# A change to a kernel

A Trainium2 kernel in Tile for eight cores. Each change is traced through the code before it is run; then its result is given, and at the end why.

## The inputs

From the reference program:

~~~python
kernel_name = 'mk_decoder_postln_d1_seqx_r4_31ab53'
~~~

The reference program's inputs, by name, type and shape, before any split over the cores:

~~~text
x: bfloat16 [4, 512, 512]
ctx_2048: bfloat16 [4, 512, 512]
L0_attn_ln_g: bfloat16 [512]
L0_attn_ln_b: bfloat16 [512]
L0_attn_Wq: bfloat16 [512, 512]
L0_attn_bq: bfloat16 [512]
L0_attn_Wk: bfloat16 [512, 512]
L0_attn_bk: bfloat16 [512]
L0_attn_Wv: bfloat16 [512, 512]
L0_attn_bv: bfloat16 [512]
L0_attn_Wo: bfloat16 [512, 512]
L0_attn_bo: bfloat16 [512]
L0_ffn_router_weight: bfloat16 [512, 64]
L0_ffn_gate_proj: bfloat16 [64, 512, 192]
L0_ffn_up_proj: bfloat16 [64, 512, 192]
L0_ffn_down_proj: bfloat16 [64, 192, 512]
~~~

## The kernel

This version passes the check below.

~~~python
import numpy as np
import concourse.bass as bass
import concourse.tile as tile
from concourse import mybir
BF = mybir.dt.bfloat16
F16 = mybir.dt.float16
F32 = mybir.dt.float32
I32 = mybir.dt.int32
U32 = mybir.dt.uint32
ALU = mybir.AluOpType
AF = mybir.ActivationFunctionType
AX = mybir.AxisListType.X
GROUPS = [list(range(8))]
NEG = -1.0e9
SCALE = 1.0 / float(np.sqrt(32.0))
def input_shard_spec():
    b = ("core_a", "core_b")
    e = ("core_a", "core_b", "hbm")
    return {
        "x": (b, None, None),
        "ctx_2048": (b, None, None),
        "L0_ffn_gate_proj": (e, None, None),
        "L0_ffn_up_proj": (e, None, None),
        "L0_ffn_down_proj": (e, None, None),
    }
def _consts():
    p = np.arange(128)
    ident = np.eye(128)
    tri = np.where(p[None, :] <= p[:, None], 0.0, NEG)
    ustrict = (p[:, None] < p[None, :]) * 1.0
    ones = np.ones((128, 128))
    cb = np.concatenate([ident, tri, ustrict, ones], axis=1)
    iotas = np.tile(np.repeat(np.arange(16.0), 8), 16)[None, :].repeat(128, 0)
    rowp1 = np.zeros((128, 16, 8))
    for bb in range(4):
        for blk in range(4):
            a = 0 if blk < 2 else 1
            h = {0: 0, 1: 1, 2: 1, 3: 0}[blk]
            rowp1[:, bb * 4 + blk, :] = (a * 1024 + (2 * bb + h) * 128 + p + 1)[:, None]
    rmat = ((p[:, None] // 8) % 8 == p[None, :] // 16) * 1.0
    emask = np.zeros((128, 8, 2))
    emask[p, p % 8, p // 64] = 1.0
    lomask = (np.arange(16)[None, :] == (p % 16)[:, None]) * 1.0
    ch = np.concatenate([iotas, rowp1.reshape(128, 128), rmat, emask.reshape(128, -1), lomask], axis=1)
    trash = np.tile(2049.0 + p[:, None] + 128.0 * np.arange(2)[None, :], (1, 8))
    return cb.astype(np.float32), ch.astype(np.float32), trash.astype(np.float32)
def kernel(tc, ins, outs):
    nc = tc.nc
    out = outs[0]
    cb_np, ch_np, trash_np = _consts()
    aux = np.zeros((8, 3, 16, 768), np.float32)
    aux[:, 0, :, 256:768] = 1.0
    aux[:, 1, :, 384:512] = 1.0
    aux[:, 2, :, 640:768] = 1.0
    for c in range(8):
        aux[c, 1, :, 0:128] = NEG if c % 2 == 0 else 0.0
        aux[c, 2, :, 128:256] = 0.0 if c % 2 == 0 else NEG
    import ml_dtypes
    cb_d = nc.inline_tensor(cb_np, name="cst_b")
    ch_d = nc.inline_tensor(ch_np, name="cst_h")
    tr_d = nc.inline_tensor(trash_np, name="cst_t")
    ax_d = nc.inline_tensor(aux.astype(ml_dtypes.bfloat16), name="cst_a")
    import contextlib
    with contextlib.ExitStack() as es:
        W = es.enter_context(tc.sbuf_pool(name="w", bufs=1))
        wk = es.enter_context(tc.sbuf_pool(name="wk", bufs=2))
        es_at = contextlib.ExitStack()
        AT = es_at.enter_context(tc.sbuf_pool(name="at", bufs=1))
        ps = es.enter_context(tc.psum_pool(name="ps", bufs=1))
        def pa(name, shape=(128, 512), dt=F32):
            return ps.tile(list(shape), dt, tag="a", bufs=3, name=name)
        def pb(name, shape=(128, 512), dt=F32):
            return ps.tile(list(shape), dt, tag="b", bufs=3, name=name)
        def py(name):
            return ps.tile([128, 512], F32, tag="y", bufs=1, name=name)
        om = ps.tile([128, 512], F32, tag="o", bufs=1, name="om")
        EV = mybir.EngineType
        es_m = contextlib.ExitStack()
        es_m.enter_context(tc.manual_schedule(engines={EV.PE}))
        es_e = contextlib.ExitStack()
        es_e.enter_context(tc.manual_schedule(engines={EV.DVE, EV.Activation, EV.Pool, EV.SP}))
        wu = W.tile([128, 512], BF, name="wu")
        nc.vector.memset(wu[:], 0.0)
        half = W.tile([128, 4], F32, name="half")
        nc.vector.memset(half[:], -0.5)
        pid = nc.sync.partition_id()
        pidg = nc.gpsimd.partition_id()
        h = pid % 2
        blk = [h * 128, (1 - h) * 128, (3 - h) * 128, (2 + h) * 128]
        xk = AT.tile([128, 4, 512], BF, name="xk")
        for i in range(4):
            xd = nc.sync.dma_start(out=xk[:, i, :], in_=ins["x"][0, bass.ds(blk[i], 128), :])
        id32 = W.tile([128, 128], F32, name="id32")
        nc.scalar.dma_start(out=id32[:], in_=cb_d[:, 0:128])
        gb = W.tile([128, 2, 4], BF, name="gb")
        nc.scalar.dma_start(out=gb[:, 0, :], in_=ins["L0_attn_ln_g"][:].rearrange("(p k) -> p k", k=4))
        nc.scalar.dma_start(out=gb[:, 1, :], in_=ins["L0_attn_ln_b"][:].rearrange("(p k) -> p k", k=4))
        def wload(name, eng, pat="(p k) n -> p k n"):
            t = AT.tile([128, 4, 512], BF, tag=name, name=name)
            kw = {"k": 4} if "(p k)" in pat else {"m": 4}
            eng.dma_start(out=t[:], in_=ins[name][:, :].rearrange(pat, **kw))
            return t
        st1 = AT.tile([128, 16, 768], BF, name="st1")
        st2 = AT.tile([128, 16, 768], BF, name="st2")
        st2f = st2[:].rearrange("p h t -> p (h t)").bitcast(F32)
        cb = W.tile([128, 512], BF, name="cb")
        nc.gpsimd.dma_start(out=cb[:], in_=cb_d[:, :])
        ident, tri, ustr, ones = (cb[:, 128 * i:128 * (i + 1)] for i in range(4))
        st1f = st1[:].rearrange("p h t -> p (h t)").bitcast(F32)
        nc.gpsimd.memset(st1f[96:128, 0:2048], 0.0)
        brow = AT.tile([12, 128], BF, name="brow")
        for i, n in enumerate(("bq", "bk", "bv")):
            nc.sync.dma_start(out=brow[4 * i:4 * i + 4, :], in_=ins["L0_attn_" + n][:].rearrange("(m p) -> m p", m=4))
        wv = wload("L0_attn_Wv", nc.sync)
        wo = wload("L0_attn_Wo", nc.sync, "(m p) n -> p m n")
        borow = AT.tile([1, 512], BF, name="borow")
        nc.sync.dma_start(out=borow[:], in_=ins["L0_attn_bo"][:].rearrange("(o n) -> o n", o=1))
        ctx = AT.tile([128, 4, 512], BF, name="ctx")
        for i in range(4):
            nc.sync.dma_start(out=ctx[:, i, :], in_=ins["ctx_2048"][0, bass.ds(blk[i], 128), :])
        gbf = W.tile([128, 2, 4], F32, name="gbf")
        vh = AT.tile([128, 4, 16, 33], BF, name="vh")
        vl = AT.tile([128, 4, 16, 33], BF, name="vl")
        v2 = AT.tile([128, 4, 16, 33], BF, name="v2")
        pg = nc.dram_tensor("pg", [2304, 512], BF)
        xg = nc.dram_tensor("xg", [2048, 512], BF)
        def warm(n):
            for _ in range(n):
                nc.tensor.matmul(om[:, 392:512], wu[:, 0:128], wu[:, 0:120], start=True, stop=True)
        def ln_rs(mv):
            rs = wk.tile([128, 1], F32, tag="rs", bufs=8, name="rs")
            nc.gpsimd.tensor_scalar_add(rs[:], mv[:, 1:2], 1e-5)
            nc.gpsimd.tensor_tensor(rs[:], rs[:], half[:, 0:1], ALU.pow)
            return rs
        def ln_stats(y):
            st = wk.tile([128, 6], F32, tag="st", bufs=4, name="st")
            nc.vector.bn_stats(st[:], y)
            mv = wk.tile([128, 2], F32, tag="mv", bufs=8, name="mv")
            nc.vector.bn_aggr(mv[:], st[:])
            return mv, ln_rs(mv)
        def ln_apply(dst, y, mv, rs):
            nc.vector.tensor_scalar(dst, y, mv[:, 0:1], rs[:, 0:1], ALU.subtract, ALU.mult)
        warm(70)
        xn = AT.tile([128, 4, 512], F32, tag="A", name="xn")
        mv4 = wk.tile([128, 4, 2], F32, bufs=1, name="mv4")
        rs4 = wk.tile([128, 4], F32, bufs=1, name="rs4")
        nb4 = wk.tile([128, 4], F32, bufs=1, name="nb4")
        def stats4(i):
            st = wk.tile([128, 6], F32, tag="st", bufs=4, name="st")
            nc.vector.bn_stats(st[:], xk[:, i, :])
            nc.vector.bn_aggr(mv4[:, i, :], st[:])
        def rs_nb(i, n):
            r = rs4[:, i:i + n]
            nc.gpsimd.tensor_scalar_add(r, mv4[:, i:i + n, 1], 1e-5)
            nc.gpsimd.tensor_tensor(r, r, half[:, 0:n], ALU.pow)
        def nb_xn(i, n):
            nc.vector.scalar_tensor_tensor(nb4[:, i:i + n], mv4[:, i:i + n, 0], -1.0, rs4[:, i:i + n], ALU.mult, ALU.mult)
            for j in range(i, i + n):
                nc.scalar.activation(out=xn[:, j, :], in_=xk[:, j, :], func=AF.Identity, scale=rs4[:, j:j + 1], bias=nb4[:, j:j + 1])
        stats4(0)
        rs_nb(0, 1)
        stats4(1)
        nb_xn(0, 1)
        stats4(2)
        wkk = wload("L0_attn_Wk", nc.scalar)
        rs_nb(1, 2)
        stats4(3)
        rs_nb(3, 1)
        nb_xn(1, 2)
        wq = wload("L0_attn_Wq", nc.scalar)
        nb_xn(3, 1)
        nc.vector.tensor_copy(gbf[:], gb[:])
        bps = pa("bps", [128, 12], BF)
        nc.tensor.transpose(bps[:], brow[:], ident[0:12, 0:12])
        bcol = W.tile([128, 12], F32, name="bcol")
        nc.vector.tensor_copy(bcol[:], bps[:])
        cbp = om[:, 0:12]
        def bias(i, w_):
            for m in range(4):
                for k in range(4):
                    nc.tensor.matmul(cbp[:, 4 * i + m:4 * i + m + 1], w_[:, k, 128 * m:128 * (m + 1)], gb[:, 1, k:k + 1], start=(k == 0), stop=(k == 3))
        bias(2, wv)
        bv2 = W.tile([128, 2, 4], BF, name="bv2")
        nc.vector.tensor_tensor(bcol[:, 8:12], bcol[:, 8:12], cbp[:, 8:12], ALU.add)
        nc.vector.tensor_copy(bv2[:, 0, :], bcol[:, 8:12])
        nc.vector.tensor_tensor(bv2[:, 1, :], bcol[:, 8:12], bv2[:, 0, :], ALU.subtract)
        cps = ps.tile([128, 512], F32, tag="y", bufs=1, name="cps")
        def crow(ms):
            for m in ms:
                for f in range(2):
                    nc.tensor.matmul(cps[:], bv2[:, f, m:m + 1].to_broadcast([128, 128]), wo[:, m, :], start=(m == 0 and f == 0), stop=False)
            if 3 in ms:
                nc.tensor.matmul(cps[:], cb[0:1, 384:512], borow[:], start=False, stop=True)
        xh = AT.tile([128, 4, 512], BF, tag="B", name="xh")
        xl = AT.tile([128, 4, 512], BF, tag="C", name="xl")
        for k in range(4):
            tp = pa("tpx")
            for i in range(4):
                nc.tensor.transpose(tp[:, 128 * i:128 * (i + 1)], xn[:, i, k::4], id32[:])
            if k > 0:
                crow([[0, 1], [2], [3]][k - 1])
            nc.scalar.activation(out=xh[:, k, :], in_=tp[:], func=AF.Identity, scale=gbf[:, 0, k:k + 1])
            nc.vector.scalar_tensor_tensor(xl[:, k, :], tp[:], gbf[:, 0, k:k + 1], xh[:, k, :], ALU.mult, ALU.subtract)
        bias(0, wq)
        bias(1, wkk)
        nc.vector.tensor_tensor(bcol[:, 0:8], bcol[:, 0:8], cbp[:, 0:8], ALU.add)
        wr = W.tile([128, 4, 64], BF, name="wr")
        nc.scalar.dma_start(out=wr[:], in_=ins["L0_ffn_router_weight"][:, :].rearrange("(p k) n -> p k n", k=4))
        nc.gpsimd.memset(st1f[96:128, 2048:6144], 0.0)
        nc.gpsimd.dma_start(out=st1[96:99, :, :], in_=ax_d[bass.ds(pidg, 1), :, :, :].rearrange("o r h q -> (o r) h q"))
        nc.gpsimd.memset(vh[:, :, :, 32:33], 1.0)
        nc.gpsimd.memset(vl[:, :, :, 32:33], 0.0)
        dn = [AT.tile([128, 4, 768], BF, tag=f"D{i}", name=f"dn{i}") for i in range(3)]
        def own(t, k):
            return t[:, k, :].rearrange("p (a o t) -> p a o t", a=2, o=2)[:, :, 0, :]
        st1v = st1[:].rearrange("p (m r) t -> p m r t", r=4)
        for mp in range(2):
            ms = slice(2 * mp, 2 * mp + 2)
            for m in (2 * mp, 2 * mp + 1):
                kp, qp = pa("kp"), pb("qp")
                cols = slice(128 * m, 128 * (m + 1))
                for k in range(4):
                    nc.tensor.matmul(kp[:], wkk[:, k, cols], xh[:, k, :], start=(k == 0), stop=False)
                    nc.tensor.matmul(kp[:], wkk[:, k, cols], xl[:, k, :], start=False, stop=(k == 3))
                for k in range(4):
                    qo = qp[:, 0:256].rearrange("p (a t) -> p a t", a=2)
                    nc.tensor.matmul(qo, wq[:, k, cols], own(xh, k), start=(k == 0), stop=False)
                    nc.tensor.matmul(qo, wq[:, k, cols], own(xl, k), start=False, stop=(k == 3))
                nc.scalar.activation(out=dn[0][:, m, 256:768], in_=kp[:], func=AF.Identity, bias=bcol[:, 4 + m:5 + m])
                nc.vector.scalar_tensor_tensor(dn[1][:, m, 256:768], kp[:], bcol[:, 4 + m:5 + m], dn[0][:, m, 256:768], ALU.add, ALU.subtract)
                nc.gpsimd.tensor_copy(dn[2][:, m, 256:768], dn[0][:, m, 256:768])
                nc.scalar.activation(out=dn[0][:, m, 0:256], in_=qp[:, 0:256], func=AF.Identity, bias=bcol[:, m:m + 1])
                nc.vector.scalar_tensor_tensor(dn[2][:, m, 0:256], qp[:, 0:256], bcol[:, m:m + 1], dn[0][:, m, 0:256], ALU.add, ALU.subtract)
                nc.gpsimd.tensor_copy(dn[1][:, m, 0:256], dn[0][:, m, 0:256])
            for b3 in range(3):
                for r in range(4):
                    eng = (nc.sync, nc.gpsimd, nc.sync)[b3]
                    eng.dma_start(out=st1v[32 * b3:32 * b3 + 32, ms, r, :], in_=dn[b3][32 * r:32 * r + 32, ms, :])
        nc.gpsimd.memset(st2f[64:128, :], 0.0)
        nc.gpsimd.dma_start(out=st2[64:67, :, :], in_=ax_d[bass.ds(pidg, 1), :, :, :].rearrange("o r h q -> (o r) h q"))
        cT = AT.tile([128, 4, 512], BF, tag="D1", name="cT")
        st2v = st2[:].rearrange("p (m r) t -> p m r t", r=4)
        cdone = []
        def ctxt(m):
            tp = pb("tpc", [128, 512], BF)
            for i in range(4):
                nc.tensor.transpose(tp[:, 128 * i:128 * (i + 1)], ctx[:, i, 128 * m:128 * (m + 1)], ident)
            nc.scalar.copy(cT[:, m, :], tp[:])
            cdone.append(m)
            if len(cdone) == 4:
                for r in range(4):
                    for row in (0, 32):
                        nc.gpsimd.dma_start(out=st2v[row:row + 32, :, r, 256:768], in_=cT[32 * r:32 * r + 32, :, :])
        vps = {}
        def vproj(i, half_):
            if half_ == 0:
                vps[i] = pb("vp")
            vp = vps[i]
            for k in (0, 1) if half_ == 0 else (2, 3):
                nc.tensor.matmul(vp[:], xh[:, k, 128 * i:128 * (i + 1)], wv[:, k, :], start=(k == 0), stop=False)
                nc.tensor.matmul(vp[:], xl[:, k, 128 * i:128 * (i + 1)], wv[:, k, :], start=False, stop=(k == 3))
            if half_ == 1:
                vp3 = vp[:].rearrange("p (h d) -> p h d", h=16)
                nc.scalar.copy(vh[:, i, :, 0:32], vp3)
                nc.vector.tensor_tensor(vl[:, i, :, 0:32], vp3, vh[:, i, :, 0:32], ALU.subtract)
        nc.gpsimd.memset(v2[:, :, :, 32:33], 1.0)
        for i in range(4):
            nc.gpsimd.tensor_copy(v2[:, i, :, 0:32], ctx[:, i, :].rearrange("p (h d) -> p h d", h=16))
        gw = W.tile([128, 8, 4, 192], BF, name="gw")
        uw = W.tile([128, 8, 4, 192], BF, name="uw")
        d0 = W.tile([128, 8, 512], BF, name="d0")
        d1 = W.tile([128, 8, 512], BF, name="d1")
        gu1 = W.tile([128, 8, 4, 128], BF, name="gu1")
        ch = W.tile([128, 2336], F16, name="ch")
        trash = W.tile([128, 16], F32, name="trash")
        nc.gpsimd.dma_start(out=ch[:], in_=ch_d[:, :])
        nc.gpsimd.dma_start(out=trash[:], in_=tr_d[:, :])
        def g_load(q):
            e2 = slice(2 * q, 2 * q + 2)
            nc.sync.dma_start(out=gw[:, e2], in_=ins["L0_ffn_gate_proj"][e2, :, :].rearrange("e (p k) n -> p e k n", k=4))
            nc.gpsimd.tensor_copy(gu1[:, e2, :, 0:64], gw[:, e2, :, 128:192])
        def u_load(q):
            e2 = slice(2 * q, 2 * q + 2)
            nc.sync.dma_start(out=uw[:, e2], in_=ins["L0_ffn_up_proj"][e2, :, :].rearrange("e (p k) n -> p e k n", k=4))
            nc.gpsimd.tensor_copy(gu1[:, e2, :, 64:128], uw[:, e2, :, 128:192])
        def d_load(q):
            e4 = slice(4 * q, 4 * q + 4)
            nc.sync.dma_start(out=d0[:, e4], in_=ins["L0_ffn_down_proj"][e4, 0:128, :].rearrange("e p n -> p e n"))
            nc.sync.dma_start(out=d1[0:64, e4], in_=ins["L0_ffn_down_proj"][e4, 128:192, :].rearrange("e p n -> p e n"))
        def z_load(a, n):
            nc.sync.dma_start(out=pg[128 * a:128 * (a + n), :].rearrange("(a p) d -> p a d", p=128), in_=wu[:].unsqueeze(1).to_broadcast([128, n, 512]))
        nc.gpsimd.memset(d1[64:128, :, :], 0.0)
        paced = []
        for q in range(4):
            paced += [lambda q=q: g_load(q), lambda q=q: u_load(q)]
        paced += [lambda: d_load(0), lambda: d_load(1), lambda: z_load(0, 4), lambda: (z_load(4, 4), z_load(8, 10))]
        es_e.close()
        iotas = ch[:, 0:2048].rearrange("p (c s e) -> p c s e", c=16, s=16)
        rowp1, rmat = ch[:, 2048:2176], ch[:, 2176:2304]
        emask = ch[:, 2304:2320].rearrange("p (e b) -> p e b", e=8)
        lomask = ch[:, 2320:2336]
        class Attention:
            def __init__(self, sx, r0, vs, post):
                self.sx, self.r0, self.vs, self.post = sx, r0, vs, post
                self.nm, self.P = {}, {}
            def q(self, hd, a):
                return self.sx[:, hd, 128 * a:128 * a + 128]
            def k(self, hd, lo, hi):
                return self.sx[:, hd, 256 + lo:256 + hi]
            def p1(self, a, u):
                g, c = u // 4, u % 4
                if (a, g) not in self.nm:
                    self.nm[a, g] = wk.tile([128, 8 if a == 0 else 4], BF, tag=f"nm{a}", bufs=3, name="nm")
                xa = pa("s1")
                if a == 0:
                    for j in range(2):
                        hd = 2 * u + j
                        nc.tensor.matmul(xa[:, 256 * j:256 * j + 256], self.q(hd, 0), self.k(hd, 0, 256), start=True, stop=True)
                        nc.tensor.matmul(xa[:, 256 * j:256 * j + 128], ident, tri, start=False, stop=True, skip_group_check=True)
                    nc.vector.reduce_max(self.nm[a, g][:, 2 * c:2 * c + 2], xa[:].rearrange("p (j k) -> p j k", j=2), axis=AX, negate=True)
                else:
                    nc.tensor.matmul(xa[:], self.q(u, 1), self.k(u, 0, 512), start=True, stop=True)
                    nc.tensor.matmul(xa[:, 256:384], ident, tri, start=False, stop=True, skip_group_check=True)
                    nc.vector.reduce_max(self.nm[a, g][:, c:c + 1], xa[:], axis=AX, negate=True)
            def row(self, a, g):
                n = 8 if a == 0 else 4
                mt = om[0:n, 264:392]
                nc.tensor.matmul(mt, self.nm[a, g][:], ident, start=True, stop=True)
                mts = wk.tile([8, 128], BF, tag="mts", bufs=3, name="mts")
                nc.scalar.copy(mts[0:n, :], mt)
                rd = nc.sync.dma_start(out=self.sx[self.r0:self.r0 + 1, n * g:n * g + n, 128 * a:128 * a + 128], in_=mts[0:n, :])
                with tc.issue_after(rd.ins):
                    paced.pop(0)()
            def s2(self, a, u):
                tt = pb("s2")
                nk = 2 if a == 0 else 4
                for j in range(4 // nk):
                    hd = 4 // nk * u + j
                    for kb in range(nk):
                        c0 = 128 * (nk * j + kb)
                        nc.tensor.matmul(tt[:, c0:c0 + 128], self.k(hd, 128 * kb, 128 * kb + 128), self.q(hd, a), start=True, stop=True)
                        if kb == 2 * a:
                            nc.tensor.matmul(tt[:, c0:c0 + 128], tri, ident, start=False, stop=True, skip_group_check=True)
                t = AT.tile([128, 512], F16, tag="pT", bufs=10, name="pT")
                nc.scalar.activation(out=t[:], in_=tt[:], func=AF.Exp, scale=SCALE)
                self.P[a, u] = t
            def av(self, a, g):
                n, nk = (8, 2) if a == 0 else (4, 4)
                o0 = 0 if a == 0 else 132 * (g % 2)
                o = om[:, o0:o0 + 33 * n].rearrange("p (i d) -> p i d", i=n)
                for i in range(n):
                    src = self.P[a, 4 * g + 4 * i // n]
                    i2 = i % (n // 4)
                    c, tot = 0, nk * len(self.vs)
                    for kb in range(nk):
                        c0 = 128 * (nk * i2 + kb)
                        for v_ in self.vs:
                            nc.tensor.matmul(o[:, i, :], src[:, c0:c0 + 128], v_[:, kb, n * g + i, :], start=(c == 0), stop=(c == tot - 1))
                            c += 1
                rc = wk.tile([128, 8, 1], F32, tag="rc", bufs=2, name="rc")
                nc.vector.reciprocal(rc[:, 0:n], o[:, :, 32:33])
                aof = wk.tile([128, 256], F32, tag="aof", bufs=2, name="aof")
                nc.vector.tensor_tensor(aof[:, 0:32 * n].rearrange("p (i d) -> p i d", i=n), o[:, :, 0:32], rc[:, 0:n].to_broadcast([128, n, 32]), ALU.mult)
                self.post(a, g, aof[:, 0:32 * n])
        aoT = AT.tile([128, 4, 2, 2, 128], BF, tag="B", name="aoT")
        hls = {}
        def post1(a, g, aof):
            w_ = 256 if a == 0 else 128
            hl = wk.tile([128, 2, 256], BF, tag="hl", bufs=4, name="hl")
            nc.scalar.copy(hl[:, 0, 0:w_], aof)
            nc.vector.tensor_tensor(hl[:, 1, 0:w_], aof, hl[:, 0, 0:w_], ALU.subtract)
            for m in range(w_ // 128):
                hls[a, w_ // 128 * g + m] = hl[:, :, 128 * m:128 * m + 128]
        xr = AT.tile([128, 2, 512], F32, tag="L0_attn_Wk", name="xr")
        xrp = AT.tile([128, 2, 2, 512], BF, tag="L0_attn_Wq", name="xrp")
        def resid():
            for a in range(2):
                nc.vector.tensor_tensor(xr[:, a, :], cps[:], xk[:, 2 * a, :], ALU.add)
                nc.gpsimd.tensor_copy(xrp[:, a, 0, :], xr[:, a, :])
                nc.gpsimd.tensor_tensor(xrp[:, a, 1, :], xr[:, a, :], xrp[:, a, 0, :], ALU.subtract)
        yps = {}
        def aot(a, ms):
            tp = pb("tpo", [128, 4, 2, 128], BF)
            for i, m in enumerate(ms):
                for f in range(2):
                    nc.tensor.transpose(tp[:, i, f, :], hls[a, m][:, f, :], ident)
            nc.scalar.copy(aoT[:, ms[0]:ms[-1] + 1, a], tp[:, 0:len(ms)])
        def wom(a, ms):
            if 0 in ms:
                yps[a] = py("yp")
                for f in range(2):
                    nc.tensor.matmul(yps[a][:], ident, xrp[:, a, f, :], start=(f == 0), stop=False)
            for m in ms:
                for f in range(2):
                    nc.tensor.matmul(yps[a][:], aoT[:, m, a, f, :], wo[:, m, :], start=False, stop=(m == 3 and f == 1))
        x1 = AT.tile([128, 2, 512], F32, tag="A", name="x1")
        x1hls = AT.tile([128, 2, 16, 64], BF, tag="D0", name="x1hls")
        def ln1(a):
            yp = yps[a]
            mv, rs = ln_stats(yp[:])
            nb = wk.tile([128, 1], F32, tag="nb", bufs=4, name="nb")
            nc.vector.scalar_tensor_tensor(nb[:], mv[:, 0:1], -1.0, rs[:], ALU.mult, ALU.mult)
            v = lambda t: t.rearrange("p (h d) -> p h d", h=16)
            nc.scalar.activation(out=x1hls[:, a, :, 0:32], in_=v(yp[:]), func=AF.Identity, scale=rs[:, 0:1], bias=nb[:, 0:1])
            nc.scalar.activation(out=x1[:, a, :], in_=yp[:], func=AF.Identity, scale=rs[:, 0:1], bias=nb[:, 0:1])
            nc.vector.tensor_tensor(x1hls[:, a, :, 32:64], v(x1[:, a, :]), x1hls[:, a, :, 0:32], ALU.subtract)
        def x1t(a):
            for g in range(2):
                tq = pb("tpq", [64, 8, 128], BF)
                for i in range(8):
                    nc.tensor.transpose(tq[:, i, :], x1hls[:, a, 8 * g + i, :], ident)
                nc.scalar.copy(st2[0:64, 8 * g:8 * g + 8, 128 * a:128 * a + 128], tq[:])
        y2 = AT.tile([128, 2, 512], F32, tag="L0_attn_Wv", name="y2")
        ysts = wk.tile([128, 2, 4, 6], F32, bufs=1, name="ysts")
        def post2(a, g, aof):
            w_ = 256 if a == 0 else 128
            cols = slice(w_ * g, w_ * g + w_)
            (nc.vector if a == 1 and g == 3 else nc.gpsimd).tensor_tensor(y2[:, a, cols], aof, x1[:, a, cols], ALU.add)
            nc.vector.bn_stats(ysts[:, a, g, :], y2[:, a, cols])
        x2f = W.tile([128, 2, 512], F32, name="x2f")
        x2 = W.tile([128, 2, 512], BF, name="x2")
        x2T = AT.tile([128, 4, 256], F32, tag="C", name="x2T")
        wr32 = W.tile([128, 4, 64], F32, name="wr32")
        nc.gpsimd.tensor_copy(wr32[:], wr[:])
        wt = W.tile([128, 8, 2, 8], BF, name="wt")
        m8 = W.tile([128, 2, 8], F32, name="m8")
        nm = W.tile([128, 2], F32, name="nmr")
        sm = W.tile([128, 2], F32, name="sm")
        ex = W.tile([128, 2, 64], F32, name="ex")
        em = W.tile([128, 2, 64], F32, name="em")
        def ln2(a):
            mv = wk.tile([128, 2], F32, tag="mv", bufs=8, name="mv")
            nc.vector.bn_aggr(mv[:], ysts[:, a, 0:2 + 2 * a, :].rearrange("p m s -> p (m s)"))
            rs = ln_rs(mv)
            ln_apply(x2f[:, a, :], y2[:, a, :], mv, rs)
        def x2t(a):
            tq = pb("tpr", [128, 4, 128])
            for k in range(4):
                nc.tensor.transpose(tq[:, k, :], x2f[:, a, k::4], id32[:])
            nc.scalar.copy(x2T[:, :, 128 * a:128 * (a + 1)], tq[:])
            nc.gpsimd.tensor_copy(x2[:, a, :], x2f[:, a, :])
        def router(a):
            lp = pb("lp", [128, 64])
            for k in range(4):
                nc.tensor.matmul(lp[:], x2T[:, k, 128 * a:128 * (a + 1)], wr32[:, k, :], start=(k == 0), stop=(k == 3))
            nc.vector.max(m8[:, a, :], lp[:])
            nc.vector.tensor_scalar_mul(nm[:, a:a + 1], m8[:, a, 0:1], -1.0)
            nc.scalar.activation(out=ex[:, a, :], in_=lp[:], func=AF.Exp, bias=nm[:, a:a + 1])
            nc.vector.tensor_scalar_max(ex[:, a, :], ex[:, a, :], 1e-30)
            nc.vector.scalar_tensor_tensor(em[:, a, :], lp[:], m8[:, a, 7:8], ex[:, a, :], ALU.is_ge, ALU.mult, accum_out=sm[:, a:a + 1])
            nc.vector.reciprocal(sm[:, a:a + 1], sm[:, a:a + 1])
            nc.vector.tensor_scalar_mul(wt[:, :, a, :], em[:, a, :].rearrange("p (s e) -> p s e", s=8), sm[:, a:a + 1])
        s_, c_ = Attention(st1, 96, (vh, vl), post1), Attention(st2, 64, (v2,), post2)
        plan = """
            s.V10 s.V00 s.V20 s.Q1 s.Q0 s.Q3 s.V21 s.Q2 s.P7 s.V01 s.RS s.Q7 s.Q4 s.Q6 s.R00 s.V30 s.Q5 s.V31 s.V11 s.S02 s.R01
            s.S00 s.P5 s.P2 s.P1 s.S03 s.P3 s.S01 s.P9 s.C0 s.P0 s.A00 s.S06 s.S04 s.R10 s.S05 s.S07 s.P8 s.P11 s.P10 s.C1 s.P12
            s.A01 s.R12 s.S10 s.T00 s.S13 s.P14 s.S12 s.P15 s.S11 s.P13 s.P4 s.S111 s.T01 s.P6 s.R13 s.S19 s.A10 s.R11 s.S18 s.S110
            s.C2 s.W0 s.S15 s.N0 s.S14 s.S17 s.A12 s.S115 s.S16 s.S114 s.S113 w5 s.A11 s.C3 s.S112 s.X0 s.T10 s.A13 s.W10 s.T11
            s.W11 s.N1 c.Q0 c.Q5 c.Q6 c.Q4 c.Q7 c.Q3 c.Q2 c.R01 c.Q1 s.X1 w4 c.R00 c.S07 c.P7 c.P0 c.P2 c.S05 c.P14 c.S04 c.P1 c.S01
            c.P3 c.P5 c.S00 c.S06 c.P8 c.R10 c.P4 c.S02 c.S03 c.P6 c.P9 c.P10 c.A00 c.R11 c.P11 c.S11 c.S10 c.S13 c.P15 c.R12 c.S12
            c.P13 c.P12 c.S15 c.S14 c.S16 c.A01 c.R13 c.S17 c.S111 c.S19 c.A10 c.S110 c.S18 c.L0 c.A11 c.S115 c.S112 c.S113 c.A12
            c.S114 c.M0 c.A13 c.O0 c.L1 w24 w3
        """
        for op in plan.split():
            if op[0] == "w":
                warm(int(op[1:]))
                continue
            at = s_ if op[0] == "s" else c_
            k_, v_ = op[2], op[3:]
            if v_ == "S":
                resid()
            elif k_ == "P":
                at.p1(1, int(v_))
            elif k_ == "Q":
                at.p1(0, int(v_))
            elif k_ in "RSAV":
                {"R": at.row, "S": at.s2, "A": at.av, "V": vproj}[k_](int(v_[0]), int(v_[1:]))
            elif k_ == "T":
                aot(int(v_[0]), {"00": [0, 1], "01": [2, 3], "10": [0, 1, 2], "11": [3]}[v_])
            elif k_ == "W":
                wom(int(v_[0]), {"0": [0, 1, 2, 3], "10": [0, 1, 2], "11": [3]}[v_])
            else:
                {"C": ctxt, "N": ln1, "X": x1t, "L": ln2, "M": x2t, "O": router}[k_](int(v_))
        warm(10)
        x2t(1)
        warm(4)
        router(1)
        warm(28)
        sj = wk.tile([128, 1], F32, name="sj")
        nc.scalar.activation(out=sj[:], in_=sm[:, 1:2], func=AF.Silu)
        wall = W.tile([128, 8, 2, 8], BF, name="wall")
        with tc.collective(replica_groups=GROUPS, shared_outs=[wall[:], xg[:, :]], sems=3) as cc:
            i1 = cc.remote_dma_broadcast_einops(wall[:].rearrange("p r a e -> p r (a e)"), wt[:].rearrange("p s a e -> p (s a e)"),
                                                remote_sem=cc.sems[0], rearrange="R p (S f) -> S p R f")
            incs = []
            for a in range(2):
                incs.append(cc.remote_dma_broadcast_einops(xg[1024 * a:1024 * (a + 1), :], x2[:, a, :], remote_sem=cc.sems[1 + a],
                                                           repeat="R p d -> S (R p) d"))
            cc.wait_inc(cc.sems[0], i1, acquire=[wall[:]])
            for a in range(2):
                cc.wait_inc(cc.sems[1 + a], incs[a], acquire=[xg[1024 * a:1024 * (a + 1), :]])
        es_at.close()
        MO = es.enter_context(tc.sbuf_pool(name="mo", bufs=1, reuse_waits="tile"))
        hbuf = [MO.tile([128, 512], BF, name=f"hbuf{i}") for i in range(3)]
        for i in range(3):
            nc.gpsimd.memset(hbuf[i][64:128, 256:512], 0.0)
        x2l = MO.tile([128, 2, 512], BF, name="x2l")
        for a in range(2):
            nc.gpsimd.tensor_tensor(x2l[:, a, :], x2f[:, a, :], x2[:, a, :], ALU.subtract)
        wl = W.tile([128, 16, 8], F16, name="wl")
        mk = W.tile([128, 16, 8], BF, name="mk")
        wv4 = wall[:].rearrange("p (b h) a e -> p b h a e", h=2)
        for bk, (hh, a) in enumerate(((0, 0), (1, 0), (1, 1), (0, 1))):
            nc.vector.tensor_single_scalar(mk[:].rearrange("p (b k) e -> p b k e", k=4)[:, :, bk, :], wv4[:, :, hh, a, :], 0.0, ALU.is_gt)
        pp = pa("pos")
        nc.tensor.matmul(pp[:, 0:128], ustr, mk[:].rearrange("p c e -> p (c e)"), start=True, stop=False)
        for c in range(15):
            nc.tensor.matmul(pp[:, 8 * (c + 1):128].rearrange("p (c e) -> p c e", e=8), ones,
                             mk[:, c:c + 1, :].to_broadcast([128, 15 - c, 8]), start=False, stop=(c == 14))
        for bk, (hh, a) in enumerate(((0, 0), (1, 0), (1, 1), (0, 1))):
            nc.vector.tensor_copy(wl[:].rearrange("p (b k) e -> p b k e", k=4)[:, :, bk, :], wv4[:, :, hh, a, :])
        off = W.tile([128, 128], F32, name="off")
        nc.vector.tensor_scalar(off[:], mk[:].rearrange("p c e -> p (c e)"), -4096.0, 4096.0, ALU.mult, ALU.add)
        pi = W.tile([128, 128], I32, name="pi")
        nc.vector.tensor_tensor(pi[:], pp[:, 0:128], off[:], ALU.add)
        hi_i = W.tile([128, 2, 128], I32, name="hi_i")
        nc.vector.tensor_single_scalar(hi_i[:, 0, :], pi[:], 4, ALU.arith_shift_right)
        nc.vector.tensor_single_scalar(hi_i[:, 1, :], pi[:], 15, ALU.bitwise_and)
        hl16 = W.tile([128, 2, 128], F16, name="hl16")
        nc.vector.tensor_copy(hl16[:], hi_i[:])
        H = MO.tile([128, 16, 128], F16, name="H")
        L = MO.tile([128, 16, 128], F16, name="L")
        RW = MO.tile([128, 2, 16, 128], F16, name="RW")
        warm(28)
        hv = [v.rearrange("p (c o e) -> p c o e", c=16, o=1) for v in (hl16[:, 0, :], hl16[:, 1, :], rowp1, wl[:].rearrange("p c e -> p (c e)"))]
        bc = lambda i, q: hv[i][:, 8 * q:8 * q + 8].to_broadcast([128, 8, 16, 8])
        se = lambda v, q: v[:, 8 * q:8 * q + 8].rearrange("p c (s e) -> p c s e", s=16)
        for q in range(2):
            nc.vector.tensor_tensor(se(L, q), bc(1, q), iotas[:, 0:8], ALU.is_equal)
            nc.vector.tensor_tensor(se(H, q), bc(0, q), iotas[:, 0:8], ALU.is_equal)
            nc.vector.tensor_tensor(se(RW[:, 0], q), se(L, q), bc(2, q), ALU.mult)
        def dmat(f):
            D = pa("D", [128, 128])
            for c in range(16):
                nc.tensor.matmul(D[:], H[:, c, :], RW[:, f, c, :], start=(c == 0), stop=(c == 15))
                if c == 7 and f == 0:
                    warm(6)
            return D
        E2 = MO.tile([128, 2, 8, 2, 16], F16, name="E2")
        E3 = MO.tile([128, 2, 16, 16], F32, name="E3")
        S = W.tile([128, 2, 16], F32, name="S")
        gidx = W.tile([128, 16], U32, name="gidx")
        tz = W.tile([128, 16], F32, name="tz")
        sidx = W.tile([128, 16], U32, name="sidx")
        S2 = pa("S2")
        def slots(f):
            D = dmat(f)
            nc.vector.tensor_tensor(E2[:, f], D[:].rearrange("p (s e o) -> p e o s", e=8, o=1).to_broadcast([128, 8, 2, 16]),
                                    emask.unsqueeze(3).to_broadcast([128, 8, 2, 16]), ALU.mult)
            if f == 0:
                warm(8)
            nc.tensor.matmul(S2[:, 256 * f:256 * f + 256], rmat, E2[:, f].rearrange("p e b s -> p (e b s)"), start=True, stop=True)
            nc.vector.tensor_tensor(E3[:, f], S2[:, 256 * f:256 * f + 256].rearrange("p (x s) -> p x s", s=16), lomask.unsqueeze(1).to_broadcast([128, 16, 16]), ALU.mult)
            nc.vector.reduce_sum(S[:, f, :], E3[:, f], axis=AX)
        slots(0)
        nc.vector.tensor_scalar(gidx[:], S[:, 0, :], -1.0, 0.0, ALU.add, ALU.max)
        for q in range(2):
            nc.vector.tensor_tensor(se(RW[:, 1], q), se(L, q), bc(3, q), ALU.mult)
        nc.vector.scalar_tensor_tensor(tz[:], S[:, 0, :], 0.0, trash[:], ALU.is_equal, ALU.mult)
        nc.vector.scalar_tensor_tensor(sidx[:], S[:, 0, :], -1.0, tz[:], ALU.add, ALU.add)
        warm(20)
        slots(1)
        warm(16)
        es_x = contextlib.ExitStack()
        es_x.enter_context(tc.manual_schedule(engines={EV.Pool}))
        xs, xeTs, gps, hs_, scat = {}, {}, {}, {}, {}
        def gather(e):
            for b in range(2):
                xs[e, b] = MO.tile([128, 512], BF, tag="xs", bufs=16, name="xs")
                nc.gpsimd.indirect_dma_start(out=xs[e, b][:], out_offset=None, in_=xg[:, :],
                                             in_offset=bass.IndirectOffsetOnAxis(ap=gidx[:, 2 * e + b:2 * e + b + 1], axis=0))
        def xpose(e):
            tp = pa("tpe", [128, 4, 256], BF)
            for b in range(2):
                for k in range(4):
                    nc.tensor.transpose(tp[:, k, 128 * b:128 * (b + 1)], xs[e, b][:, k::4], ident)
            xeTs[e] = MO.tile([128, 4, 256], BF, tag="xeT", bufs=3, name="xeT")
            nc.vector.tensor_copy(xeTs[e][:], tp[:])
        def gateup(e):
            gp, gq = pb("gp"), pb("gq", [128, 256])
            for w_, dst in ((gw[:, e, :, 0:128], gp[:, 0:256]), (uw[:, e, :, 0:128], gp[:, 256:512]), (gu1[:, e], gq[:])):
                for k in range(4):
                    nc.tensor.matmul(dst, w_[:, k, :], xeTs[e][:, k, :], start=(k == 0), stop=(k == 3))
            s0 = MO.tile([128, 512], BF, tag="s0", bufs=2, name="s0")
            hh = hbuf[e % 3]
            nc.scalar.activation(out=s0[:, 0:256], in_=gp[:, 0:256], func=AF.Silu)
            nc.vector.tensor_tensor(hh[:, 0:256], s0[:, 0:256], gp[:, 256:512], ALU.mult)
            nc.scalar.activation(out=s0[0:64, 256:512], in_=gq[0:64, :], func=AF.Silu)
            nc.vector.tensor_tensor(hh[0:64, 256:512], s0[0:64, 256:512], gq[64:128, :], ALU.mult)
            hs_[e] = hh
        def down(e):
            for b in range(2):
                yp = pa("yp2")
                nc.tensor.matmul(yp[:], hs_[e][:, 128 * b:128 * b + 128], d0[:, e, :], start=True, stop=False)
                nc.tensor.matmul(yp[:], hs_[e][:, 256 + 128 * b:256 + 128 * b + 128], d1[:, e, :], start=False, stop=True)
                ys = MO.tile([128, 512], BF, tag="ys", bufs=12, name="ys")
                nc.scalar.activation(out=ys[:], in_=yp[:], func=AF.Copy, scale=S[:, 1, 2 * e + b:2 * e + b + 1])
                scat[e, b] = ys
        def scatter(e):
            first = None
            for b in range(2):
                c = 2 * e + b
                di = nc.gpsimd.indirect_dma_start(out=pg[:, :], out_offset=bass.IndirectOffsetOnAxis(ap=sidx[:, c:c + 1], axis=0),
                                                  in_=scat[e, b][:], in_offset=None, compute_op=ALU.add)
                if b == 1:
                    tc.declare_no_dep(di.ins, first.ins, reason="the two halves of an expert hold different tokens")
                first = di
        for e in range(5):
            gather(e)
        xpose(0)
        gateup(0)
        xpose(1)
        down(0)
        scatter(0)
        gather(5)
        xpose(2)
        gateup(1)
        for e in range(2, 8):
            if e < 7:
                xpose(e + 1)
            if e == 2:
                down(1)
            gateup(e)
            if e > 2:
                down(e - 1)
            scatter(e - 1)
            if e + 4 < 8:
                gather(e + 4)
        down(7)
        scatter(7)
        part = MO.tile([128, 2, 8, 512], BF, name="part")
        with tc.collective(replica_groups=GROUPS, shared_outs=[part[:]], sems=2) as cc:
            incs = []
            for a in range(2):
                incs.append(cc.remote_dma_broadcast_einops(part[:, a], pg[1024 * a:1024 * (a + 1), :], remote_sem=cc.sems[a],
                                                           rearrange="R (S p) d -> S p R d"))
            for a in range(2):
                cc.wait_inc(cc.sems[a], incs[a], acquire=[part[:, a]])
        es_x.close()
        warm(60)
        yfs = [pa("yf") for a in range(2)]
        for a in range(2):
            nc.tensor.matmul(yfs[a][:], ident, x2[:, a, :], start=True, stop=False)
            nc.tensor.matmul(yfs[a][:], ident, x2l[:, a, :], start=False, stop=False)
        warm(160)
        xo = MO.tile([128, 2, 512], BF, name="xo")
        for a in range(2):
            for r in range(8):
                nc.tensor.matmul(yfs[a][:], ident, part[:, a, r, :], start=False, stop=(r == 7))
            mv, rs = ln_stats(yfs[a][:])
            ln_apply(xo[:, a, :], yfs[a][:], mv, rs)
            if a == 0:
                warm(4)
        es_m.close()
        fin = MO.tile([128, 2, 8, 512], BF, name="fin")
        with tc.collective(replica_groups=GROUPS, shared_outs=[fin[:]], sems=2) as cc:
            incs = []
            for a in range(2):
                incs.append(cc.remote_dma_broadcast_einops(fin[:, a], xo[:, a, :], remote_sem=cc.sems[a], repeat="R p d -> S p R d"))
            for a in range(2):
                cc.wait_inc(cc.sems[a], incs[a], acquire=[fin[:, a]])
        for a in range(2):
            fv = fin[:, a].rearrange("p (b h) d -> p b h d", h=2)
            for hh in range(2):
                bk = (hh if a == 0 else 3 - hh) * 128
                eng = nc.sync if hh == 0 else nc.scalar
                eng.dma_start(out=out[:, bk:bk + 128, :].rearrange("b t d -> t b d"), in_=fv[:, :, hh, :])
~~~

## The check

Each version is built for the chip and then run in the instruction-level simulator with its race detector on. The run must end, and the outputs must be finite and agree with the reference within bounds. A version can fail by a data race, a semaphore race, a deadlock, NaN or inf, wrong values, a read of memory that it has not written, or a refusal by the build. The simulator fills memory that was never written with NaN and refuses most reads of bytes that still belong to an earlier tile. Tile gives a tile its slot at its first write; tiles of one tag take their slots in the order in which the code first writes them, while other ready work may be reordered; a deadlock over slots is found when the kernel is built.

## Change 1, to the kernel above

~~~diff
--- before.py
+++ after.py
@@ -452,14 +452,14 @@
             nc.vector.tensor_scalar_mul(wt[:, :, a, :], em[:, a, :].rearrange("p (s e) -> p s e", s=8), sm[:, a:a + 1])
         s_, c_ = Attention(st1, 96, (vh, vl), post1), Attention(st2, 64, (v2,), post2)
         plan = """
-            s.V10 s.V00 s.V20 s.Q1 s.Q0 s.Q3 s.V21 s.Q2 s.P7 s.V01 s.RS s.Q7 s.Q4 s.Q6 s.R00 s.V30 s.Q5 s.V31 s.V11 s.S02 s.R01
-            s.S00 s.P5 s.P2 s.P1 s.S03 s.P3 s.S01 s.P9 s.C0 s.P0 s.A00 s.S06 s.S04 s.R10 s.S05 s.S07 s.P8 s.P11 s.P10 s.C1 s.P12
-            s.A01 s.R12 s.S10 s.T00 s.S13 s.P14 s.S12 s.P15 s.S11 s.P13 s.P4 s.S111 s.T01 s.P6 s.R13 s.S19 s.A10 s.R11 s.S18 s.S110
-            s.C2 s.W0 s.S15 s.N0 s.S14 s.S17 s.A12 s.S115 s.S16 s.S114 s.S113 w5 s.A11 s.C3 s.S112 s.X0 s.T10 s.A13 s.W10 s.T11
-            s.W11 s.N1 c.Q0 c.Q5 c.Q6 c.Q4 c.Q7 c.Q3 c.Q2 c.R01 c.Q1 s.X1 w4 c.R00 c.S07 c.P7 c.P0 c.P2 c.S05 c.P14 c.S04 c.P1 c.S01
-            c.P3 c.P5 c.S00 c.S06 c.P8 c.R10 c.P4 c.S02 c.S03 c.P6 c.P9 c.P10 c.A00 c.R11 c.P11 c.S11 c.S10 c.S13 c.P15 c.R12 c.S12
-            c.P13 c.P12 c.S15 c.S14 c.S16 c.A01 c.R13 c.S17 c.S111 c.S19 c.A10 c.S110 c.S18 c.L0 c.A11 c.S115 c.S112 c.S113 c.A12
-            c.S114 c.M0 c.A13 c.O0 c.L1 w24 w3
+            s.RS s.V10 s.V00 s.Q1 s.V01 s.Q0 s.Q3 s.Q2 s.V11 s.P7 s.V30 s.P4 s.P6 s.R00 s.V20 s.Q7 s.Q6 s.V31 s.Q5 s.S02 s.Q4 s.P11
+            s.S01 s.P8 s.S00 s.R01 s.P9 s.S03 s.P5 s.V21 s.A00 s.P15 s.S06 s.S04 s.P0 s.S05 s.R11 s.P10 s.P3 s.S07 s.P12 s.C0 s.P1
+            s.A01 s.T00 s.P13 s.R12 s.S14 s.S17 s.S16 s.P14 s.C1 s.P2 s.S15 s.R13 s.T01 s.S19 s.R10 s.S111 s.W0 s.S113 s.N0 s.S18
+            s.S115 s.A11 s.S12 s.S10 s.S13 s.S11 s.S112 s.S110 s.A10 s.C2 s.S114 s.A12 w11 s.C3 s.X0 s.T10 s.A13 s.W10 s.T11 s.W11
+            s.N1 w6 c.Q2 c.Q0 c.Q3 c.Q1 c.Q7 c.Q4 c.Q5 c.R00 s.X1 c.Q6 w5 c.P0 c.P8 c.P13 c.R01 c.S01 c.P6 c.S03 c.S00 c.P1 c.P2
+            c.P3 c.S02 c.S06 c.P14 c.P5 c.R10 c.P7 c.S04 c.P4 c.S05 c.P9 c.S07 c.P10 c.R11 c.P11 c.S12 c.S11 c.P15 c.S13 c.P12 c.R12
+            c.S10 c.A01 c.S15 c.S17 c.R13 c.S16 c.S14 c.A00 c.S110 c.S19 c.A10 c.S111 c.S18 c.L0 c.S115 c.A11 c.S114 c.S113 c.S112
+            c.A12 c.M0 c.A13 c.O0 c.L1 w24 w3
         """
         for op in plan.split():
             if op[0] == "w":
~~~

### Trace

1. The diff has one hunk, the `plan` string. It permutes the s and c operations and changes warm counts: `w5` becomes `w11`, `w4` becomes `w6`, and a `w5` follows `c.Q6`. Touched by order only, among others: PSUM tags a (3), b (3), y (1) and bank `om`; pool tags `nm0`/`nm1` (3 each), `pT` (10), `hl` (4), B, D1, D0 and the Wk/Wq/Wv slots; rows 96 of `st1` and 64 of `st2`; the `paced` list. No shape or semaphore changes.

2. Completeness.
   - s.P lists 7,4,6,11,8,9,5,15,0,10,3,12,1,13,14,2: all 16.
   - s.S0 lists 2,1,0,3,6,4,5,7. s.S1 lists 4,7,6,5,9,11,13,8,15,2,0,3,1,12,10,14: all 16.
   - c.P lists 0,8,13,6,1,2,3,14,5,7,4,9,10,11,15,12: 16.
   - c.S0 lists 1,3,0,2,6,4,5,7. c.S1 lists 2,1,3,0,5,7,6,4,10,9,11,8,15,14,13,12: 16.
   - Q has eight per attention, and rows number 6 + 6 = 12. `paced` holds 8 + 4 = 12 entries, so `paced.pop(0)()` empties it exactly.

3. Does every row follow all of its maxima, and every S follow its row? `row` reads `self.nm[a, g]`, then writes the shift row that `s2` reads through `self.q`.
   - s: R00 follows Q1,Q0,Q3,Q2. R01 follows Q7,Q6,Q5,Q4. R11 follows P7,P4,P6,P5. R12 follows P11,P8,P9,P10. R13 follows P15,P12,P13,P14. R10 follows P0,P3,P1,P2.
   - s: S02, S01 and S00 come after R00. S06 is after R01. S14, S17, S16 and S15 are after R11. S19 and S111 are after R12. S113 and S115 are after R13. S12 is after R10.
   - c: R00 follows Q2,Q0,Q3,Q1. R01 follows Q7,Q4,Q5,Q6. R10 follows P0..P3. R11 follows P6,P5,P7,P4. R12 follows P8..P11. R13 follows P13,P14,P15,P12. S12 follows R10, S15 follows R11, S110 follows R12, and S115 follows R13.
   
   No maximum is taken after its shift row was written, and no exponential precedes its row.

4. `nm1` has three slots for four groups. In s the first writes are g1 (P7), g2 (P11), g3 (P15), then g0 (P0), and P0 precedes `s.R11`. Can this lock? The matmul of P0 writes only tag a; its `reduce_max` needs the slot. On PE only S05 lies before R11, and R11 reads g1, whose four maxima (7,4,6,5) are already issued. `es_e.close()` stands before the plan, so DVE is not held to code order here. R11 runs, g1 is released, and P0's reduction goes on.

5. The same in c: P0 (g0), P8 (g2), P13 (g3), then P6 (g1) is the fourth. P6's reduction waits for `c.R10`, and so does P5's, since it writes the same tile. Each holds a tag-a bank, so two of three. P1, P2, P3 and P14 pass through the remaining banks before P5 is issued, and R10 uses `om`, not tag a. R10 needs only P0..P3, so it runs and frees g0's slot; then P6 and P5 finish, and P7 has a bank. No cycle.

6. `pT` has ten slots.
   - s: S02,S01,S00,S03 then A00 (4 live); S06,S04,S05,S07 then A01. Next come S14,S17,S16,S15,S19,S111,S113,S18,S115: 9 live. A11 reads units 4..7 and leaves 5. S12,S10,S13,S11 make 9, S112 makes 10, S110 would be the 11th. Its `Exp` waits while its scores sit in one tag-b bank.
   - The next PE operation is A10, which reads units 0..3, already written, and uses `om`. It frees four, so S110 proceeds. S114 makes 8. A12 (units 8..11) and A13 (12..15) have all their inputs.

7. `pT` in c: eight S0 tiles, then S12 and S11 make 10. S13 and S10 are the 11th and 12th, holding two of three tag-b banks. Before A01, PE meets only P15, P12 (tag a) and R12 (`om`). A01 reads `P[0, 4..7]`, all written, and frees four, leaving 8. S15 and S17 fill to 10; S16 and S14 stall with two banks; R13 uses `om`; then A00 reads `P[0, 0..3]` and frees four. After it, S110 and S19 make 10, A10 leaves 6, S111, S18 and S115 make 9, A11 leaves 5, and three more make 8. Does this rest on slots being reused in any order rather than in strict rotation? The old c order had 4 + 7 = 11 tiles before A01 with the oldest tiles still held, and strict rotation would have jammed three tag-b banks there, so slots must come from a free pool.

8. `vproj` halves: V10/V11, V00/V01, V30/V31, V20/V21 are each in order. At most two vp banks are open at once, and between V20 and V21 one stays open while S02, S01, S00 and S03 share the other two, so PE goes on. Each open group has its own bank, so another group's `start` cannot clear its bits; the Trainium skill's PSUM page limits that clear to one bank. A00 and A01 read `vh` blocks 0 and 1, written by V01 and V11 earlier. A11 reads blocks 2 and 3, after V31 and V21.

9. `s.RS` is now first. `xr` and `xrp` take the slots of `wkk` and `wq`, last read by the kp/qp matmuls before the plan. `cps` was closed by `crow([3])`. W0 takes tag y after `resid` has read `cps`, and W10 comes after N0 has read `yps[0]`. That closes.

10. Output side of self attention. T00 and T01 follow A00 and A01 and precede W0; T10 needs A10, A11 and A12, all earlier; T11 follows A13. `hl` holds at most A11, A10, A12 and A13 late: four. `aoT` reuses `xh`, whose last reader V21 precedes T00.

11. Cross inputs. C0..C3 all precede X0 and c.Q2, so the fourth `ctxt` writes the keys in time. N0 precedes X0, and N1 precedes X1. X1 now sits after c.R00, before c.Q6: it writes `st2[0:64, ..., 128:256]`, while c.R00 writes partition 64, columns 0:128, so they do not overlap. c.P0 follows X1.

12. Bank `om`: av columns 0:264, row 264:392, warm 392:512. Every group there opens and closes within one call on PE, and Tile orders the same-bank reads. c.A01 before c.A00 only changes the order of `y2` and `ysts` pieces; L0 follows both, M0 follows L0, O0 follows M0, and L1 follows A13.

13. Forecast: no dependency is inverted and each slot shortage resolves. The riskiest place is c.S13 and c.S10 waiting for `pT` with two tag-b banks held; `src = self.P[a, 4 * g + 4 * i // n]` in c.A01, reading only tiles already written and needing no tag-b bank, closes it. The version should pass.

Verdict before the run: it passes the check (chance of passing: 90 in 100).

### Result

The version passed the check.

## Why change 1 passed

A near version deadlocked:

~~~text
concourse.bass_interp.DeadlockException: Deadlock detected!
Tile pT_807 (needed by I-808, InstActivation from kernel.py::345) is waiting for a slot of tag 'pT' (without tag= or offset=, a tile's tag is its name) of pool 'at' (bufs=10); all of that tag's slots are held by pT_645, pT_659, pT_677, pT_691, pT_699, pT_731, pT_748, pT_766, pT_779, pT_794.
Tile s2_833 (needed by I-834, InstMatmult from kernel.py::341) is waiting for a slot of tag 'b' of pool 'ps' (bufs=3); all of that tag's slots are held by s2_800, s2_809, s2_824.
If the tiles on a line above must be live at the same time, raise bufs= for their tag or give some of them another tag.
[cut]
~~~

From that version to this one:

~~~diff
--- before.py
+++ after.py
@@ -453,12 +453,12 @@
         s_, c_ = Attention(st1, 96, (vh, vl), post1), Attention(st2, 64, (v2,), post2)
         plan = """
-            s.RS s.V10 s.V30 s.P0 s.P1 s.P4 s.V31 s.V11 s.P6 s.P3 s.P7 s.V20 s.P2 s.V00 s.Q4 s.P11 s.R10 s.P10 s.V01 s.P5 s.V21 s.Q1
-            s.R11 s.S10 s.Q2 s.S12 s.P8 s.Q3 s.S11 s.Q0 s.S13 s.S16 s.Q5 s.Q7 s.R00 s.Q6 s.S17 s.P15 s.P9 s.S15 s.R01 s.P13 s.S14
-            s.P14 s.S02 s.R12 s.S00 s.P12 s.S01 s.S03 s.R13 s.S06 s.S07 s.S05 s.S04 s.A00 s.S111 s.S110 s.S18 s.A01 s.S19 s.C0 s.T00
-            s.A11 s.T01 s.S115 s.S112 s.A12 s.W0 s.S113 s.N0 s.S114 s.A10 s.C1 s.A13 s.C2 s.T10 s.C3 w7 s.X0 s.W10 s.T11 s.W11 s.N1
-            w15 c.Q1 c.Q3 c.Q7 c.Q5 c.Q2 c.Q0 s.X1 c.Q4 c.Q6 c.R00 c.P0 c.P11 c.R01 c.P9 c.P2 c.P3 c.S00 c.S03 c.P6 c.P4 c.S02 c.P1
-            c.S07 c.P8 c.S04 c.P7 c.R10 c.P10 c.S06 c.P5 c.S01 c.P13 c.S05 c.R12 c.P12 c.R11 c.S13 c.P15 c.S11 c.S12 c.A01 c.S10
-            c.P14 c.S110 c.S19 c.S16 c.R13 c.S15 c.A00 c.S17 c.S18 c.A10 c.S14 c.S111 c.L0 c.S115 c.A11 c.S114 c.S112 c.S113 c.A12
-            c.M0 c.A13 c.O0 c.L1 w24 w3
+            s.RS s.V10 s.V00 s.Q1 s.V01 s.Q0 s.Q3 s.Q2 s.V11 s.P7 s.V30 s.P4 s.P6 s.R00 s.V20 s.Q7 s.Q6 s.V31 s.Q5 s.S02 s.Q4 s.P11
+            s.S01 s.P8 s.S00 s.R01 s.P9 s.S03 s.P5 s.V21 s.A00 s.P15 s.S06 s.S04 s.P0 s.S05 s.R11 s.P10 s.P3 s.S07 s.P12 s.C0 s.P1
+            s.A01 s.T00 s.P13 s.R12 s.S14 s.S17 s.S16 s.P14 s.C1 s.P2 s.S15 s.R13 s.T01 s.S19 s.R10 s.S111 s.W0 s.S113 s.N0 s.S18
+            s.S115 s.A11 s.S12 s.S10 s.S13 s.S11 s.S112 s.S110 s.A10 s.C2 s.S114 s.A12 w11 s.C3 s.X0 s.T10 s.A13 s.W10 s.T11 s.W11
+            s.N1 w6 c.Q2 c.Q0 c.Q3 c.Q1 c.Q7 c.Q4 c.Q5 c.R00 s.X1 c.Q6 w5 c.P0 c.P8 c.P13 c.R01 c.S01 c.P6 c.S03 c.S00 c.P1 c.P2
+            c.P3 c.S02 c.S06 c.P14 c.P5 c.R10 c.P7 c.S04 c.P4 c.S05 c.P9 c.S07 c.P10 c.R11 c.P11 c.S12 c.S11 c.P15 c.S13 c.P12 c.R12
+            c.S10 c.A01 c.S15 c.S17 c.R13 c.S16 c.S14 c.A00 c.S110 c.S19 c.A10 c.S111 c.S18 c.L0 c.S115 c.A11 c.S114 c.S113 c.S112
+            c.A12 c.M0 c.A13 c.O0 c.L1 w24 w3
         """
         for op in plan.split():
~~~

The tightest place is the `pT` tag with `bufs=10`. In the c part eight a=0 tiles plus S12 and S11 fill it. S13 and S10 are the 11th and 12th, so their scores hold two of the three tag-b banks. The next PE operation that matters is `c.A01`. Its source tiles, `self.P[a, 4 * g + 4 * i // n]`, are units 4..7, already exponentiated, and it accumulates in `om`, so it needs no tag-b bank. It frees four slots. `c.A00` does the same after S16 and S14, and `s.A10` after S110.

The near version fills the tag with S10, S12, S11, S13, S16, S17, S15, S14, S02 and S00. S01, S03 and S06 then keep all three tag-b banks and S07 needs a fourth, while the first `av`, `s.A00`, stands after `s.S07 s.S05 s.S04`. PE follows code order under `manual_schedule(engines={EV.PE})`, so no reader is reached. The message fits: it lists ten held `pT` tiles, and tiles of one tag are first written in code order, so `pT_807`, the eleventh, is S01; `s2_800` to `pT_807` leaves room for the six matmuls of an a=0 unit. The three held `s2` tiles are then those of S01, S03 and S06, and `s2_833` is that of S07. The differing plan lines move `s.A00` to after four tiles.

The rule comes from the code and the message: stalled exponentials must leave a tag-b bank for every tag-b operation that PE meets before the next `av`. No program results, so nothing reaches a chip.

The trace in hindsight. The forecast was right. Steps 6 and 7 decided it: they recount `pT` and tag b at each `av`, and the counts hold: 11 tiles asked for at `s.A10`, 12 at `c.A01`, 12 again at `c.A00`, never more than two tag-b banks stalled. Step 7's inference of a free pool from the old c order (4 held plus 7 new) is sound, and the pass agrees with it. The pass also settles the `nm1` waits of steps 4 and 5, where P0 and P6 are the fourth group. The trace named no second fault, and no step rested on left-out lines.

To carry over. When a change reorders operations on an engine kept in code order, count at each consumer how many producers have asked for a slot beyond `bufs`, and check that the stalled ones leave a bank for every PE operation before that consumer.
